# A change to a kernel

A Trainium2 kernel in raw Bass. Each change is traced through the code before it is run; then its result is given, and at the end why.

## The inputs

The reference program's inputs, by name, type and shape:

~~~text
L0_attn_x: float32 [8, 512, 128]
L0_attn_ln_g: float32 [128]
L0_attn_ln_b: float32 [128]
L0_attn_Wq: float32 [128, 128]
L0_attn_bq: float32 [128]
L0_attn_Wk: float32 [128, 128]
L0_attn_bk: float32 [128]
L0_attn_Wv: float32 [128, 128]
L0_attn_bv: float32 [128]
L0_attn_Wp: float32 [128, 128]
L0_attn_Wo: float32 [128, 128]
L0_attn_bo: float32 [128]
L0_attn_u_bias: float32 [16, 8]
L0_attn_v_bias: float32 [16, 8]
L0_ffn_rW: float32 [128, 8]
L0_ffn_rb: float32 [8]
L0_ffn_W1: float32 [8, 128, 512]
L0_ffn_b1: float32 [8, 512]
L0_ffn_W2: float32 [8, 512, 128]
L0_ffn_b2: float32 [8, 128]
L0_ffn_sW1: float32 [2, 128, 512]
L0_ffn_sb1: float32 [2, 512]
L0_ffn_sW2: float32 [2, 512, 128]
L0_ffn_sb2: float32 [2, 128]
L0_c: float32 [8, 128]
L0_wmod: float32 [128, 768]
L1_attn_Wq: float32 [128, 128]
L1_attn_Wk: float32 [128, 128]
L1_attn_Wv: float32 [128, 128]
L1_attn_Wo: float32 [128, 128]
L1_attn_lq1: float32 [8]
L1_attn_lk1: float32 [8]
L1_attn_lq2: float32 [8]
L1_attn_lk2: float32 [8]
L1_ffn_router_w: float32 [8, 128]
L1_ffn_router_b: float32 [8]
L1_ffn_w1: float32 [8, 128, 512]
L1_ffn_b1: float32 [8, 512]
L1_ffn_w2: float32 [8, 512, 128]
L1_ffn_b2: float32 [8, 128]
L1_ffn_gamma: float32 [128]
L1_ffn_beta: float32 [128]
L1_c: float32 [8, 128]
L1_wmod: float32 [128, 768]
~~~

## The kernel

This version passes the check below. Parts that the changes do not touch are left out, as marked.

~~~python
import math
from contextlib import ExitStack
import concourse.bass as bass
from concourse import mybir
F32 = mybir.dt.float32
BF16 = mybir.dt.bfloat16
ALU = mybir.AluOpType
ACT = mybir.ActivationFunctionType
AX_X = mybir.AxisListType.X
P = 128
B = 8
S = 512
D = 128
NB = S // P
HG = 4
GH = 4
DH = 8
NG = B * HG
PARTS = 6
KC = PARTS * DH
KM = 64
# ... lines 22 to 28 left out
SCALE = DH ** -0.5
# ... lines 30 to 36 left out
def build(nc, a, out):
    with ExitStack() as ctx:
        def sb(name, shape, dt=F32, scope=ctx):
            return scope.enter_context(nc.sbuf_tensor(name, shape, dt))
# ... lines 41 to 44 left out
        qs_d = dram("qs_d", [NG, KC, GH * S], BF16)
        qv_d = dram("qv_d", [NG, KC, GH * S], BF16)
        ks_d = dram("ks_d", [NG, KC, GH * S], BF16)
        ws_d = dram("ws_d", [HG, KC, GH * 2 * P], BF16)
        vx_d = dram("vx_d", [NG, P, NB * GH * 32])
# ... lines 50 to 52 left out
        o_d = dram("o_d", [NG, 32, GH, S])
        nm_d = dram("nm_d", [NG, GH, S], BF16)
        qs1_d = dram("qs1_d", [NG, KC, GH * S], BF16)
        ks1_d = dram("ks1_d", [NG, KC, GH * S], BF16)
        vx1_d = dram("vx1_d", [NG, P, NB * GH * 32])
        x1t_d = dram("x1t_d", [B, P, S])
        o1_d = dram("o1_d", [NG, GH, 32, S])
        mod_d = dram("mod_d", [2, B, P, 6])
        ident = sb("ident", [P, P])
        identb = sb("identb", [P, P], BF16)
# ... lines 63 to 101 left out
        bank = [ctx.enter_context(nc.psum_tensor(n, [P, S], F32))
# ... lines 103 to 117 left out
        S_DVE = ["eps", "ones", "bias_u", "bias_v", "bias_sh", "identb", "masks", "pe_hi", "pe_lo", "silu_1p", "silu_r", "silu",
# ... lines 119 to 146 left out
        def setup_sp(sp):
            for dst, src in const_loads:
                sp.dma_start(dst, src).then_inc(load_const, 16)
            for dst, src in ffn_loads:
                sp.dma_start(dst, src).then_inc(load_ffn, 16)
# ... lines 152 to 161 left out
        def setup_v(v):
# ... lines 163 to 169 left out
            vec_e.tensor_copy(identb[:, :], ident[:, :]).then_inc(setup_dve, 1)
# ... lines 171 to 179 left out
            vec_e.tensor_tensor(silu_b[:, :], silu_a[:, :], ct[:, :, :].rearrange("p l b -> p (l b)"),
                                ALU.mult).then_inc(setup_dve, 1)
# ... lines 182 to 191 left out
            vec_e.tensor_scalar(g_t, gates, 0.0, 2.0, ALU.is_ge, ALU.mult).then_inc(setup_dve, 1)
            vec_e.scalar_tensor_tensor(out=g_s, in0=gates, scalar=-1.0, in1=gates, op0=ALU.mult,
# ... lines 194 to 197 left out
            vec_e.scalar_tensor_tensor(out=gates, in0=g_t, scalar=-1.0, in1=g_s, op0=ALU.add,
                                       op1=ALU.mult).then_inc(setup_dve, 1)
            for i in range(2):
                vec_e.tensor_tensor(lam_t[:, 8 + i * DH:8 + (i + 1) * DH], lam_in[:, 2 * i * DH:(2 * i + 1) * DH],
                                    lam_in[:, (2 * i + 1) * DH:(2 * i + 2) * DH], ALU.mult).then_inc(setup_dve, 1)
# ... lines 203 to 213 left out
            vec_e.scalar_tensor_tensor(out=lam(6), in0=lam(5), scalar=-1.0, in1=lam(5), op0=ALU.mult,
# ... lines 215 to 220 left out
            vec_e.tensor_tensor(lam(7), lam_out[:, 0:1], lam_out[:, 0:1], ALU.mult).then_inc(setup_dve, 1)
            vec_e.tensor_tensor(lam_out[:, 1:2], lam_out[:, 0:1], lam(5), ALU.mult).then_inc(setup_dve, 1)
            v.wait_ge(setup_dve, sat(S_DVE, "lam_sq"))
            vec_e.tensor_scalar(lam_out[:, 2:3], lam(7), SQUARE_SUM_LIMIT / 16, None, ALU.mult).then_inc(setup_dve, 1)
            vec_e.tensor_scalar(lam_out[:, 3:4], lam(7), EPS, 1e-19, ALU.mult, ALU.max).then_inc(setup_dve, 1)
            v.wait_ge(setup_pe, sat(S_PE, "lam"))
            vec_e.tensor_copy(lam_cols[:, :], bank[1][:, 0:4]).then_inc(setup_dve, 1)
            src = wpt
            for i in range(3):
                vec_e.tensor_copy(wp_part[i][:, :], src[:, :]).then_inc(setup_dve, 1)
                if i < 2:
                    v.wait_ge(setup_dve, sat(S_DVE, f"wp{i + 1}"))
                    vec_e.tensor_tensor(wp_rest[:, :], src[:, :], wp_part[i][:, :], ALU.subtract).then_inc(setup_dve, 1)
                    v.wait_ge(setup_dve, sat(S_DVE, f"wr{i + 1}"))
                src = wp_rest
            v.wait_ge(load_ffn, 16 * len(ffn_loads))
            vec_e.tensor_scalar(down_b2[:, :], down_b[:, :], 2.0, None, ALU.mult).then_inc(setup_dve, 1)
# ... lines 238 to 245 left out
        def setup_a(act):
            act.wait_ge(load_const, 16 * len(const_loads))
            nc.scalar.activation(silu_a[:, :], ct[:, :, :].rearrange("p l b -> p (l b)"), ACT.Exp,
                                 scale=-1.0).then_inc(setup_act, 1)
# ... lines 250 to 268 left out
        qs = [sb(f"qs{i}", [KM + 1, GH, S], BF16, heads_scope) for i in range(2)]
        ks = [sb(f"ks{i}", [KM + 1, GH, S], BF16, heads_scope) for i in range(2)]
        qvs = [sb(f"qvs{i}", [KC, GH, S], BF16, heads_scope) for i in range(2)]
        wps = [sb(f"wps{i}", [KC, GH, 2 * P], BF16, heads_scope) for i in range(2)]
# ... lines 273 to 294 left out
        def one(ap, b):
            return ap[b] if isinstance(b, int) else ap[bass.ds(b, 1)].squeeze(0)
        def groups(ap, b):
            return ap[HG * b:HG * (b + 1)] if isinstance(b, int) else ap[bass.ds(HG * b, HG)]
        def store_stack(sp, dst, b, parts, order, done):
            for slot in range(PARTS):
                sp.dma_start(groups(dst, b)[:, slot * DH:(slot + 1) * DH].rearrange("g d (h n) -> g (d h) n", h=GH),
# ... lines 302 to 304 left out
        class Count:
            def __init__(self, name):
                self.sem, self.credit = sem(name), CREDIT
                counts.append(self)
            def at(self, value):
                return value + self.credit
# ... lines 311 to 314 left out
            def at(self, step, b):
                return self.credit * (b + 1) + self.steps.index(step) + 1
        class Layernorm:
# ... lines 318 to 322 left out
            def mean(self, src, pe_steps):
                nc.tensor.matmul(self.stat[:, :], mean_w[:, :], src[:, :], start=True, stop=True).then_inc(pe_steps.sem, 1)
# ... lines 325 to 335 left out
            def exp(self, act, tag, b, act_steps):
                act.wait_ge(act_steps.sem, act_steps.at(f"{tag}_log", b))
                nc.scalar.activation(self.rstd[:, :], self.log_var[:, :], ACT.Exp, scale=-0.5).then_inc(act_steps.sem, 1)
# ... lines 339 to 341 left out
            def center(self, v, tag, b, src, pe_steps, dve_steps):
                v.wait_ge(pe_steps.sem, pe_steps.at(f"{tag}_mean", b))
                nc.vector.tensor_tensor(self.centered[:, :], src[:, :], self.stat[:, :], ALU.subtract).then_inc(dve_steps.sem, 1)
            def norm(self, v, tag, b, act_steps, dve_steps):
                v.wait_ge(act_steps.sem, act_steps.at(f"{tag}_rstd", b))
                nc.vector.tensor_tensor(self.normed[:, :], self.centered[:, :], self.rstd[:, :], ALU.mult).then_inc(dve_steps.sem, 1)
            def affine(self, v, tag, b, dst, mul, add, dve_steps):
                v.wait_ge(dve_steps.sem, dve_steps.at(f"{tag}_norm", b))
                nc.vector.tensor_scalar(dst[:, :], self.normed[:, :], mul, add, ALU.mult, ALU.add).then_inc(dve_steps.sem, 1)
        ln0 = Layernorm("ln0_", bank[6])
        ln1 = Layernorm("ln1_", bank[7])
        def split_part(queue, eng, i, src, parts, remainder, steps, tag, b):
            if i:
                src = remainder
                queue.wait_ge(steps.sem, steps.at(f"{tag}_r{i}", b))
            eng.tensor_tensor(parts[i][:, :], src[:, :], ones_col[:, :].broadcast_to([P, S]), ALU.mult).then_inc(steps.sem, 1)
            if i < 2:
                queue.wait_ge(steps.sem, steps.at(f"{tag}_{i + 1}", b))
                eng.tensor_tensor(remainder[:, :], src[:, :], parts[i][:, :], ALU.subtract).then_inc(steps.sem, 1)
        def split(queue, eng, src, parts, remainder, steps, tag, b):
            for i in range(3):
                split_part(queue, eng, i, src, parts, remainder, steps, tag, b)
# ... lines 364 to 391 left out
        def proj_sp(sp):
            def load_x(b):
                sp.wait_ge(p0_pe.sem, p0_pe.at("x_t", b - 1))
                sp.dma_start(x_tok[:, :, :], one(x_v, b)).then_inc(x_loaded.sem, 16)
            def load_mod(b):
                sp.wait_ge(p0_dve.sem, p0_dve.at("a_mod", b - 1))
                sp.dma_start(modv[:, :], one(mod_d[0], b)).then_inc(mod_loaded.sem, 16)
            def store_x(b):
                sp.wait_ge(p0_dve.sem, p0_dve.at("x_t", b))
                sp.dma_start(one(xt_d, b), xt[:, :]).then_inc(xt_stored.sem, 16)
            def stage2(b):
                sp.wait_ge(p2_act.sem, p2_act.at("v_x", b))
                sp.dma_start(one(vt_d, b), vt[:, :]).then_inc(v_stored.sem, 16)
# ... lines 405 to 407 left out
                sp.dma_start(one(ed_d, b), edge[:, :]).then_inc(edge_stored.sem, 16)
# ... lines 409 to 414 left out
            def body(adaln_of, _, project_of):
# ... lines 416 to 426 left out
            with sp.Fori(PROJ_STAGES - 1, B - 1) as t:
# ... lines 428 to 433 left out
        def proj_v(v):
# ... lines 435 to 445 left out
            def biases(b):
# ... lines 447 to 454 left out
                ve.tensor_tensor(edge_prod[:, 0:S - 1], qu[:, 0:S - 1], kt[:, 1:S], ALU.mult).then_inc(p2_dve.sem, 1)
# ... lines 456 to 492 left out
            with v.Fori(PROJ_STAGES - 1, B) as t:
# ... lines 494 to 496 left out
        def proj_pool(g):
            with g.Fori(0, B) as b:
# ... lines 499 to 501 left out
        def proj_a(act):
# ... lines 503 to 534 left out
            with act.Fori(PROJ_STAGES - 1, B) as t:
# ... lines 536 to 538 left out
        def proj_t(pe):
# ... lines 540 to 589 left out
            with pe.Fori(PROJ_STAGES - 1, B) as t:
# ... lines 591 to 593 left out
        def layer0_heads():
# ... lines 595 to 619 left out
            def init_buffers(v):
# ... lines 621 to 627 left out
                for i in range(2):
                    nc.vector.memset(ks[i][KM:KM + 1, :, :], 1.0).then_inc(heads_init, 1)
            def g_of(r, par):
                return 2 * r + par
            def load_pos(sp, g, r, par):
                sp.dma_start(qvs[par][:, :, :].rearrange("k h n -> k (h n)"), one(qv_d, g)).then_inc(pos_loaded[par].sem, 16)
                sp.dma_start(wps[par][:, :, :].rearrange("k h n -> k (h n)"),
                             one(ws_d, g % HG)).then_inc(pos_loaded[par].sem, 16)
            def load_qk(sp, g, par):
                sp.dma_start(qs[par][0:KC].rearrange("k h n -> k (h n)"), one(qs_d, g)).then_inc(qk_loaded[par].sem, 16)
                sp.dma_start(ks[par][0:KC].rearrange("k h n -> k (h n)"), one(ks_d, g)).then_inc(qk_loaded[par].sem, 16)
            def load_val(sp, g, par):
                sp.dma_start(val[par][:, :, :, :].rearrange("p t h d -> p (t h d)"), one(vx_d, g)).then_inc(val_loaded[par].sem, 16)
            def send_max(sp, g, par):
                sp.wait_ge(neg_max_ready.sem, neg_max_ready.at(g + 1))
                for h in range(GH):
                    sp.dma_start(qs[par][KM:KM + 1, h, :], neg_max[32 * h:32 * h + 1, :]).then_inc(neg_max_sent.sem, 16)
                sp.dma_start(one(nm_d, g), neg_max[0:P:32, :]).then_inc(neg_max_sent.sem, 16)
            def sp_group(sp, g, par, nxt):
                if nxt is not None:
# ... lines 648 to 650 left out
                    if not (isinstance(gn, int) and gn + 1 >= NG):
# ... lines 652 to 658 left out
            def store(sp, g):
# ... lines 660 to 662 left out
                sp.dma_start(one(o_d, g).rearrange("r h n -> h r n"), out_sb[:, :]).then_inc(out_stored.sem, 16)
            def sp_all(sp):
# ... lines 665 to 672 left out
                with sp.Fori(1, NG // 2 - 1) as r:
                    sp_group(sp, g_of(r, 0), 0, (g_of(r, 1), r, 1))
                    sp_group(sp, g_of(r, 1), 1, (g_of(r + 1, 0), r + 1, 0))
                sp_group(sp, NG - 2, 0, (NG - 1, NG // 2 - 1, 1))
                sp_group(sp, NG - 1, 1, None)
                store(sp, NG - 1)
                sp.wait_ge(out_stored.sem, out_stored.at(16 * NG))
                sp.wait_ge(neg_max_sent.sem, neg_max_sent.at(n_sent * NG))
# ... lines 681 to 688 left out
            def pe_max(pe, n, r, par, h, ib):
                item = n_rot + h * NB + ib
                dst = max_bank[item % 2]
# ... lines 692 to 694 left out
                i0 = ib * P
                q_blk = qs[par][0:KC, h, i0:i0 + P]
# ... lines 697 to 701 left out
                nc.tensor.matmul(dst[:, :], q_blk, ks[par][0:KC, h, :], start=True, stop=False, skip_group_check=True)
                if ib < NB - 1:
                    nc.tensor.matmul(dst[:, i0 + P:S], a_hi[par][:, h, i0 + 1:i0 + P + 1], pe_hi[:, i0 + P:S],
                                     start=False, stop=False, skip_group_check=True)
                    nc.tensor.matmul(dst[:, i0 + P:i0 + P + 1], identb[:, :], corner, start=False, stop=False,
                                     skip_group_check=True)
                nc.tensor.matmul(dst[:, 0:i0 + P], a_hi[par][:, h, i0:i0 + P], pe_hi[:, S:S + i0 + P],
                                 start=False, stop=False, skip_group_check=True)
                nc.tensor.matmul(dst[:, i0:i0 + P], identb[:, :], mask_low, start=False, stop=True,
                                 skip_group_check=True).then_inc(max_ready.sem, 1)
                dia = maxdiag_bank[:, i0:i0 + P]
                nc.tensor.matmul(dia, q_blk, ks[par][0:KC, h, i0:i0 + P], start=True, stop=False)
                nc.tensor.matmul(dia, a_hi[par][:, h, i0 + 1:i0 + P + 1], pe_hi[:, i0:i0 + P], start=False, stop=False)
                mm = nc.tensor.matmul(dia, identb[:, :], mask_up, start=False, stop=True)
                if ib == NB - 1:
                    mm.then_inc(diag_ready.sem, 1)
            def pe_max_rows(pe, n):
                pe.wait_ge(max_padded.sem, max_padded.at(n + 1))
                pe.wait_ge(neg_max_ready.sem, neg_max_ready.at(n))
                for ib in range(NB):
                    mm = nc.tensor.matmul(maxdiag_bank[:, ib * P:(ib + 1) * P], max_pad[:, ib, :], identb[:, :],
                                          start=True, stop=True)
                mm.then_inc(max_turned.sem, 1)
            def pe_exp(pe, g, par, jb, h):
                u = jb * GH + h
                dst = exp_bank[u % 2]
                j0 = jb * P
                k_blk = ks[par][:, h, j0:j0 + P]
# ... lines 730 to 732 left out
                def position(out_ap, table, cols, stop=False):
                    for pe_part, a_part in ((pe_hi, a_hi), (pe_hi, a_lo), (pe_lo, a_hi)):
                        mm = nc.tensor.matmul(out_ap, pe_part[:, table + j0:table + j0 + P], a_part[par][:, h, cols],
                                              start=False, stop=False, skip_group_check=True)
                    return mm
                nc.tensor.matmul(dst[:, :], k_blk, qs[par][:, h, :], start=True, stop=False, skip_group_check=True)
                if jb:
                    position(dst[:, 0:j0], 0, slice(1, j0 + 1))
                    nc.tensor.matmul(dst[:, j0 - 1:j0], identb[:, :], corner_t, start=False, stop=False, skip_group_check=True)
                position(dst[:, j0:S], S, slice(j0, S))
                nc.tensor.matmul(dst[:, j0:j0 + P], identb[:, :], mask_t_low, start=False, stop=True,
                                 skip_group_check=True).then_inc(exp_ready.sem, 1)
# ... lines 745 to 747 left out
                nc.tensor.matmul(dia, k_blk, qs[par][:, h, j0:j0 + P], start=True, stop=False, skip_group_check=True)
                position(dia, 0, slice(j0 + 1, j0 + P + 1))
                mm = nc.tensor.matmul(dia, identb[:, :], mask_t_up, start=False, stop=True, skip_group_check=True)
                if h == GH - 1:
                    mm.then_inc(expdiag_ready.sem, 1)
            def pe_pv(pe, g, r, par, jb):
# ... lines 754 to 757 left out
                for h in range(GH):
                    nc.tensor.matmul(out_bank[32 * h:32 * h + 32, :], val[par][:, jb, h, :], prob[jb % 2][:, h, :],
                                     start=(jb == 0), stop=False, skip_group_check=True)
                pe.wait_ge(expdiag_used.sem, expdiag_used.at(NB * g + jb + 1))
                for h in range(GH):
                    mm = nc.tensor.matmul(out_bank[32 * h:32 * h + 32, jb * P:(jb + 1) * P], val[par][:, jb, h, :],
                                          prob_diag[jb % 2][:, h, :], start=False, stop=(jb == NB - 1),
                                          skip_group_check=True)
# ... lines 766 to 783 left out
            def pe_all(pe):
# ... lines 785 to 789 left out
                with pe.Fori(1, NG // 2 - 1) as r:
                    pe_group(pe, g_of(r, 0), r, 0, (g_of(r, 1), r, 1))
                    pe_group(pe, g_of(r, 1), r, 1, (g_of(r + 1, 0), r + 1, 0))
                pe_group(pe, NG - 2, NG // 2 - 1, 0, (NG - 1, NG // 2 - 1, 1))
                pe_group(pe, NG - 1, NG // 2 - 1, 1, None)
                pe_pv(pe, NG - 1, None, 1, NB - 1)
            def dve_rotations(v, n):
                for h in range(GH):
                    for k, (dst, table) in enumerate(((rot_c, rot_cos), (rot_s, rot_sin))):
# ... lines 799 to 801 left out
                        nc.vector.tensor_tensor(dst[h % 2][:, :], max_bank[k][:, :], table[:, :],
                                                ALU.mult).then_inc(max_used.sem, 1)
            def dve_maxima(v, n):
# ... lines 805 to 819 left out
                nc.vector.tensor_scalar(neg_max[:, :], maxdiag_bank[:, :], -1.0, None, ALU.mult).then_inc(neg_max_ready.sem, 1)
# ... lines 821 to 832 left out
            def dve_all(v):
# ... lines 834 to 839 left out
                with v.Fori(1, NG // 2 - 1) as r:
                    dve_group(v, g_of(r, 0), (g_of(r, 1), r, 1))
                    dve_group(v, g_of(r, 1), (g_of(r + 1, 0), r + 1, 0))
                dve_group(v, NG - 2, (NG - 1, NG // 2 - 1, 1))
                dve_group(v, NG - 1, None)
                dve_out(v, NG - 1)
# ... lines 846 to 858 left out
            def pool_all(g):
                g.wait_ge(heads_init, n_init)
                pool_prepare(g, 0, 0)
                with g.Fori(0, NG // 2 - 1) as r:
                    pool_prepare(g, g_of(r, 1), 1)
                    pool_prepare(g, g_of(r + 1, 0), 0)
                pool_prepare(g, NG - 1, 1)
            def act_group(act, g):
                for jb in range(NB):
                    for h in range(GH):
# ... lines 869 to 872 left out
                        nc.scalar.activation(prob[jb % 2][:, h, :], exp_bank[u % 2][:, :], ACT.Exp,
                                             scale=SCALE).then_inc(exp_used.sem, 1)
                    act.wait_ge(expdiag_ready.sem, expdiag_ready.at(NB * g + jb + 1))
                    nc.scalar.activation(prob_diag[jb % 2][:, :, :].rearrange("p h n -> p (h n)"),
                                         expdiag_bank[jb % 2][:, :], ACT.Exp, scale=SCALE).then_inc(expdiag_used.sem, 1)
            def act_all(act):
                with act.Fori(0, NG) as g:
# ... lines 880 to 936 left out
        def three_stages(eng, stage1, stage2, both):
            stage1(0)
            both(0, 1, None)
            with eng.Fori(1, B - 1) as b:
# ... lines 941 to 943 left out
        def ffn_sp(sp):
            def loads(b):
# ... lines 946 to 949 left out
                for hg in range(HG):
                    sp.dma_start(negm[32 * hg:32 * hg + 32, :], groups(nm_d, b)[hg].unsqueeze(0).broadcast_to([DH, GH, S])
                                 ).then_inc(merge_loaded.sem, 16)
                sp.dma_start(edge_in[:, :], one(ed_d, b)).then_inc(merge_loaded.sem, 16)
                sp.dma_start(v_next[:, 0:S - 1], one(vt_d, b)[:, 1:S]).then_inc(merge_loaded.sem, 16)
                sp.dma_start(xt[:, :], one(xt_d, b)).then_inc(merge_loaded.sem, 16)
                sp.wait_ge(f1_dve.sem, f1_dve.at("keep_mod", b - 1))
                sp.dma_start(modv[:, :], one(mod_d[0], b)).then_inc(mod0_loaded.sem, 16)
            def send_weights(b):
                sp.wait_ge(f1_dve.sem, f1_dve.at("w_t", b))
                sp.dma_start(one(w_d, b), w_t[:, :]).then_inc(w_sent.sem, 16)
            def spread_weights(b):
                sp.wait_ge(w_sent.sem, w_sent.at(16 * (b + 1)))
                sp.wait_ge(f2_dve.sem, f2_dve.at("x2", b - 1))
                sp.dma_start(w_all[:, :, :], one(w_d, b).partition_broadcast(P)).then_inc(w_spread.sem, 16)
            def load_mod1(b):
                sp.wait_ge(f3_dve.sem, f3_dve.at("d_mod", b - 1))
                sp.dma_start(modn[:, :], one(mod_d[1], b)).then_inc(mod1_loaded.sem, 16)
            def store_x2(b):
                sp.wait_ge(f2_dve.sem, f2_dve.at("x2", b))
                sp.dma_start(one(x1t_d, b), x2[:, :]).then_inc(x2_stored.sem, 16)
# ... lines 971 to 999 left out
        def ffn_v(v):
            ve = nc.vector
            def merge(b):
                v.wait_ge(merge_loaded.sem, merge_loaded.at(merge_dmas * (b + 1)))
                ve.scalar_tensor_tensor(out=new_max[:, :], in0=negm[:, :], scalar=-1.0, in1=edge_in[:, :],
                                        op0=ALU.mult, op1=ALU.max).then_inc(f1_dve.sem, 1)
                v.wait_ge(f1_dve.sem, f1_dve.at("new_max", b))
                ve.scalar_tensor_tensor(out=arg[:, 0, :], in0=negm[:, :], scalar=-1.0, in1=new_max[:, :],
                                        op0=ALU.mult, op1=ALU.subtract).then_inc(f1_dve.sem, 1)
                ve.tensor_tensor(arg[:, 1, :], edge_in[:, :], new_max[:, :], ALU.subtract).then_inc(f1_dve.sem, 1)
            def merged(b):
                v.wait_ge(f1_act.sem, f1_act.at("w_b", b))
                ve.tensor_tensor(num[:, :], num[:, :], wgt[:, 0, :], ALU.mult).then_inc(f1_dve.sem, 1)
                ve.tensor_tensor(head[:, :], v_next[:, :], wgt[:, 1, :], ALU.mult).then_inc(f1_dve.sem, 1)
# ... lines 1014 to 1018 left out
                ve.tensor_tensor(head[:, :], num[:, :], new_max[:, :], ALU.mult).then_inc(f1_dve.sem, 1)
            def residual1(b):
                v.wait_ge(f1_pe.sem, f1_pe.at("attn", b))
                v.wait_ge(mod0_loaded.sem, mod0_loaded.at(16 * (b + 1)))
                ve.tensor_scalar(new_max[:, :], bank[6][:, :], col["bo"], modv[:, GA:GA + 1], ALU.add,
                                 ALU.mult).then_inc(f1_dve.sem, 1)
# ... lines 1025 to 1029 left out
            def router(b):
# ... lines 1031 to 1035 left out
                ve.tensor_tensor(raw[:, :, :], logits[:, :, :], top[:, :].unsqueeze(2).broadcast_to([P, NB, NE]),
                                 ALU.subtract).then_inc(f1_dve.sem, 1)
                other = logits[:, :, :].unsqueeze(2).broadcast_to([P, NB, NE, NE])
                this = logits[:, :, :].unsqueeze(3).broadcast_to([P, NB, NE, NE])
# ... lines 1040 to 1044 left out
                ve.tensor_tensor(eq_v, eq_v, tie_low[:, :].unsqueeze(1).broadcast_to([P, NB, NE * NE]),
                                 ALU.mult).then_inc(f1_dve.sem, 1)
# ... lines 1047 to 1054 left out
                ve.tensor_tensor(w_tok[:, :, :], raw[:, :, :], rank[:, :, :], ALU.mult).then_inc(f1_dve.sem, 1)
# ... lines 1056 to 1060 left out
                ve.tensor_tensor(w_tok[:, :, :], w_tok[:, :, :], top[:, :].unsqueeze(2).broadcast_to([P, NB, NE]),
                                 ALU.mult).then_inc(f1_dve.sem, 1)
# ... lines 1063 to 1086 left out
            def shared(b):
# ... lines 1088 to 1090 left out
                ve.tensor_scalar(moe[:, :], bank[4][:, :], sh_bias[:, :], 1.0 / NSH, ALU.add, ALU.mult).then_inc(f2_dve.sem, 1)
            def weigh(b, i):
# ... lines 1093 to 1096 left out
                ve.tensor_tensor(term[i % 2][:, :], bank[4 + i % 2][:, :], w_all[:, EXPERTS[i], :],
                                 ALU.mult).then_inc(weighted.sem, 1)
            def residual2(b):
                v.wait_ge(summed.sem, summed.at(NE * (b + 1)))
                v.wait_ge(x2_stored.sem, x2_stored.at(16 * b))
                ve.scalar_tensor_tensor(out=x2[:, :], in0=moe[:, :], scalar=mod_kept[:, GB:GB + 1], in1=x1_kept[:, :],
                                        op0=ALU.mult, op1=ALU.add).then_inc(f2_dve.sem, 1)
# ... lines 1104 to 1175 left out
        def ffn_pool(g):
            def den_merge(b):
                g.wait_ge(f1_act.sem, f1_act.at("w_b", b))
                nc.gpsimd.tensor_tensor(den[:, :], den[:, :], wgt[:, 0, :], ALU.mult).then_inc(f1_pool.sem, 1)
# ... lines 1180 to 1207 left out
        def ffn_a(act):
            def merge(b):
                for i, name in enumerate(("arg_a", "arg_b")):
                    act.wait_ge(f1_dve.sem, f1_dve.at(name, b))
                    nc.scalar.activation(wgt[:, i, :], arg[:, i, :], ACT.Exp, scale=SCALE).then_inc(f1_act.sem, 1)
# ... lines 1213 to 1221 left out
            def values(b):
                act.wait_ge(f3_pe.sem, f3_pe.at("v_x", b))
                act.wait_ge(v1_stored.sem, v1_stored.at(16 * b))
                for t in range(NB):
                    src = bank[7][:, t * P:(t + 1) * P].rearrange("p (g h d) -> p g h d", g=HG, h=2)
                    for x in range(2):
                        last_copy = nc.scalar.copy(vx1[:, :, t, x:GH:2, 0:2 * DH], src)
# ... lines 1229 to 1299 left out
                                     start=True, stop=False)
                    mm = nc.tensor.matmul(bank[6][:, t * NE:(t + 1) * NE], ones_row[:, :], rows[:, P:P + NE],
                                          start=False, stop=True)
                mm.then_inc(f1_pe.sem, 1)
            def turn_weights(b):
                pe.wait_ge(f1_dve.sem, f1_dve.at("w_tok", b))
                for t in range(NB):
                    mm = nc.tensor.transpose(bank[6][0:NE, t * P:(t + 1) * P], w_tok[:, t, :], ident[:, :])
                mm.then_inc(f1_pe.sem, 1)
            def mean_d(b):
                pe.wait_ge(f2_dve.sem, f2_dve.at("x2", b))
                pe.wait_ge(f3_act.sem, f3_act.at("v_x", b - 1))
                ln1.mean(x2, f3_pe)
            def project_q(b):
                pe.wait_ge(f3_dve.sem, f3_dve.at("d_mod", b))
                nc.tensor.matmul(bank[7][:, :], w1w[:, 0:P], h2[:, :], start=True, stop=True).then_inc(f3_pe.sem, 1)
            def project_k(b):
                pe.wait_ge(f3_dve.sem, f3_dve.at("q", b))
                nc.tensor.matmul(bank[7][:, :], w1w[:, P:2 * P], h2[:, :], start=True, stop=True).then_inc(f3_pe.sem, 1)
            def project_v(b):
                pe.wait_ge(f3_dve.sem, f3_dve.at("k", b))
                for t in range(NB):
                    mm = nc.tensor.matmul(bank[7][:, t * P:(t + 1) * P], h2[:, t * P:(t + 1) * P], w1w[:, 2 * P:3 * P],
                                          start=True, stop=True)
                mm.then_inc(f3_pe.sem, 1)
            def stage1(b):
                project_out(b)
                mean_c(b)
                ln0.var(pe, "c", b, f1_act, f1_pe)
                router(b)
                turn_weights(b)
            def both(b, ahead, behind):
                pe.wait_ge(f1_dve.sem, f1_dve.at("h_lo", b))
                up(b, 0)
                up(b, 1)
                if behind is not None:
                    mean_d(behind)
                for i in range(NX):
                    if 1 <= i < NX - 1:
                        up(b, i + 1)
                    if i == 1 and behind is not None:
                        ln1.var(pe, "d", behind, f3_act, f3_pe)
                    if i == 3 and behind is not None:
                        project_q(behind)
                    if i == 4 and behind is not None:
                        project_k(behind)
                    if i == 4 and ahead is not None:
                        project_out(ahead)
                    if i == 5 and ahead is not None:
                        mean_c(ahead)
                    if i == 5 and behind is not None:
                        project_v(behind)
                    if i == 6 and ahead is not None:
                        ln0.var(pe, "c", ahead, f1_act, f1_pe)
                    if i == 8 and ahead is not None:
                        router(ahead)
                    down(b, i)
                if ahead is not None:
                    turn_weights(ahead)
            def last(b):
                mean_d(b)
                ln1.var(pe, "d", b, f3_act, f3_pe)
                project_q(b)
                project_k(b)
                project_v(b)
            three_stages(pe, stage1, last, both)
# ... lines 1366 to 1389 stand in the diff
        h1_copied = Count("h1_copied")
        h1_stored = Count("h1_stored")
        UNITS = NB * GH
        def following(g, k, r):
            if isinstance(g, int) and g + 1 >= NG:
                return None
            return g + 1, (k + 1) % H1_BUFS, r + (k + 1) // H1_BUFS
# ... lines 1397 to 1403 stand in the diff
                sp.dma_start(one(o1_d, g), out_sb1[:, :]).then_inc(h1_stored.sem, 16)
# ... lines 1405 to 1410 stand in the diff
                for k in range(H1_BUFS):
                    group(H1_BUFS * r + k, k, r)
            for k in range(H1_BUFS):
                group(NG - H1_BUFS + k, k, NG // H1_BUFS - 1)
            sp.wait_ge(h1_stored.sem, h1_stored.at(16 * NG))
        def h1_t(pe):
            def max_unit(n, k, r, m):
                h, ib = m // NB, m % NB
                dst = max_bank[m % 2]
                if m == 0:
# ... lines 1421 to 1433 stand in the diff
                mm.then_inc(h1_turned.sem, 1)
            def exp_unit(g, k, u):
# ... lines 1436 to 1446 stand in the diff
            def values(g, k, jb):
                pe.wait_ge(h1_exp_used.sem, h1_exp_used.at(UNITS * g + GH * (jb + 1)))
                if jb == 0:
                    pe.wait_ge(h1_copied.sem, h1_copied.at(g))
                j0 = jb * P
                for h in range(GH):
                    mm = nc.tensor.matmul(out_bank[32 * h:32 * h + 32, j0:S], val_h1[k][:, jb, h, :],
                                          prob_h1[jb % 2][:, h, j0:S], start=(jb == 0), stop=(jb == NB - 1),
                                          skip_group_check=True)
                mm.then_inc(h1_pv_done.sem, 1)
            def group(g, k, r, first=False):
                ahead = following(g, k, r)
# ... lines 1459 to 1465 stand in the diff
                    if s == 1 and not first:
# ... lines 1467 to 1473 stand in the diff
                max_unit(0, 0, 0, m)
            turn_maxima(0)
            for k in range(H1_BUFS):
                group(k, k, 0, first=(k == 0))
            with pe.Fori(1, NG // H1_BUFS - 1) as r:
                for k in range(H1_BUFS):
                    group(H1_BUFS * r + k, k, r)
            r = NG // H1_BUFS - 1
            for k in range(H1_BUFS):
                group(H1_BUFS * r + k, k, r)
            values(NG - 1, H1_BUFS - 1, NB - 1)
        def h1_v(v):
            ve = nc.vector
            def row_maxima(n, h):
                for ib in range(NB):
                    m = h * NB + ib
                    v.wait_ge(h1_max_ready.sem, h1_max_ready.at(UNITS * n + m + 1))
                    ve.tensor_reduce(row_max1[:, h, ib:ib + 1], max_bank[m % 2][:, 0:(ib + 1) * P], AX_X,
# ... lines 1492 to 1501 stand in the diff
                ve.tensor_copy(out_sb1[:, :], out_bank[:, :]).then_inc(h1_copied.sem, 1)
            def group(g, k, r, first=False):
                ahead = following(g, k, r)
                if ahead is not None:
                    row_maxima(ahead[0], 0)
                if not first:
                    sums(g - 1)
                if ahead is not None:
# ... lines 1510 to 1520 stand in the diff
            for k in range(H1_BUFS):
                group(k, k, 0, first=(k == 0))
            with v.Fori(1, NG // H1_BUFS - 1) as r:
                for k in range(H1_BUFS):
                    group(H1_BUFS * r + k, k, r)
            r = NG // H1_BUFS - 1
            for k in range(H1_BUFS):
# ... lines 1528 to 1534 stand in the diff
                        act.wait_ge(h1_pv_done.sem, h1_pv_done.at(NB * g + jb - 1))
# ... lines 1536 to 1541 stand in the diff
        num2, den2 = [tsb(f"num2_{i}", [P, S]) for i in range(2)], [tsb(f"den2_{i}", [P, S]) for i in range(2)]
        rec2 = [tsb(f"rec2_{i}", [P, S]) for i in range(2)]
        diff, diff_normed, limited = tsb("diff", [P, S]), tsb("diff_normed", [P, S]), tsb("limited", [P, S])
        x3, x3_kept, x4 = tsb("x3", [P, S]), tsb("x3_kept", [P, S]), tsb("x4", [P, S])
        modt, modt_out = tsb("modt", [P, 6]), tsb("modt_out", [P, 6])
        h3 = tsb("h3", [P, S])
        act_hid = tsb("act_hid", [P, HC, S])
        ffn_out, final = tsb("ffn_out", [P, S]), tsb("final", [P, S])
        out_tok = tsb("out_tok", [P, NB, D])
        ln2 = Layernorm("ln2_", bank[4], tail_scope)
        tail_scope.close()
        den_loaded, num_loaded = Count("den_loaded"), Count("num_loaded")
        x1_loaded, modt_loaded, modt_out_loaded = Count("x1_loaded"), Count("modt_loaded"), Count("modt_out_loaded")
        out_done = Count("out_done")
        t0_dve = Steps("t0_dve", "r_0", "r_1", "n_0", "n_1", "diff")
        t1_dve = Steps("t1_dve", "o_limit", "o_norm")
        t1_act = Steps("t1_act", "o_square", "o_log", "o_rstd")
        t1_pe = Steps("t1_pe", "o_var")
        t2_dve = Steps("t2_dve", "x3", "e_center", "e_norm", "e_mod")
        t2_act = Steps("t2_act", "e_square", "e_log", "e_rstd")
        t2_pe = Steps("t2_pe", "attn", "e_mean", "e_var")
        t3_dve = Steps("t3_dve", "keep_x3", "y", "f_center", "f_norm", "f_mod", "x4")
        t3_act = Steps("t3_act", "relu0", "relu1", "relu2", "relu3", "f_square", "f_log", "f_rstd")
        t4_act, t4_pe = Steps("t4_act", "out"), Steps("t4_pe", "out")
        t3_pe = Steps("t3_pe", "up0", "up1", "up2", "up3", "down", "f_mean", "f_var")
        out_v = out.rearrange("b (t p) d -> b p t d", p=P)
        TAIL_STAGES = 5
        def tail_sp(sp):
            def load_sums(b):
                sp.wait_ge(t0_dve.sem, t0_dve.at("diff", b - 1))
                og = groups(o1_d, b)
                for x in range(2):
                    sp.dma_start(den2[x][:, :], og[:, x:GH:2, 2 * DH:4 * DH]).then_inc(den_loaded.sem, 16)
                for x in range(2):
                    sp.dma_start(num2[x][:, :], og[:, x:GH:2, 0:2 * DH]).then_inc(num_loaded.sem, 16)
            def load_residual(b):
                sp.wait_ge(t2_dve.sem, t2_dve.at("x3", b - 1))
                sp.dma_start(xt[:, :], one(x1t_d, b)).then_inc(x1_loaded.sem, 16)
                sp.wait_ge(t2_dve.sem, t2_dve.at("e_mod", b - 1))
                sp.dma_start(modt[:, :], one(mod_d[1], b)).then_inc(modt_loaded.sem, 16)
            def load_gate(b):
                sp.wait_ge(t3_dve.sem, t3_dve.at("x4", b - 1))
                sp.dma_start(modt_out[:, :], one(mod_d[1], b)).then_inc(modt_out_loaded.sem, 16)
            def store(b):
                sp.wait_ge(t4_act.sem, t4_act.at("out", b))
                sp.dma_start(one(out_v, b), out_tok[:, :, :]).then_inc(out_done.sem, 16)
            def body(merge_of, norm_of, _, expert_of, out_of):
                if expert_of is not None:
                    load_gate(expert_of)
                if merge_of is not None:
                    load_sums(merge_of)
                if out_of is not None:
                    store(out_of)
                if norm_of is not None:
                    load_residual(norm_of)
            for t in range(TAIL_STAGES - 1):
                body(*elements(t, TAIL_STAGES))
            with sp.Fori(TAIL_STAGES - 1, B) as t:
                body(*elements(t, TAIL_STAGES))
            for t in range(B, B + TAIL_STAGES - 1):
                body(*elements(t, TAIL_STAGES))
            sp.wait_ge(out_done.sem, out_done.at(16 * B))
        def tail_v(v):
            ve = nc.vector
            def inverse(b, x):
                v.wait_ge(den_loaded.sem, den_loaded.at(32 * (b + 1)))
                ve.reciprocal(rec2[x][:, :], den2[x][:, :]).then_inc(t0_dve.sem, 1)
            def merge(b):
                v.wait_ge(num_loaded.sem, num_loaded.at(32 * (b + 1)))
                v.wait_ge(t0_dve.sem, t0_dve.at("r_0", b))
                ve.scalar_tensor_tensor(out=num2[0][:, :], in0=num2[0][:, :], scalar=lam_cols[:, 0:1],
                                        in1=rec2[0][:, :], op0=ALU.mult, op1=ALU.mult).then_inc(t0_dve.sem, 1)
                v.wait_ge(t0_dve.sem, t0_dve.at("r_1", b))
                ve.tensor_tensor(num2[1][:, :], num2[1][:, :], rec2[1][:, :], ALU.mult).then_inc(t0_dve.sem, 1)
                v.wait_ge(t0_dve.sem, t0_dve.at("n_1", b))
                v.wait_ge(t1_dve.sem, t1_dve.at("o_norm", b - 1))
                ve.scalar_tensor_tensor(out=diff[:, :], in0=num2[1][:, :], scalar=lam_cols[:, 1:2], in1=num2[0][:, :],
                                        op0=ALU.mult, op1=ALU.add).then_inc(t0_dve.sem, 1)
            def diff_norm(b):
                v.wait_ge(t1_act.sem, t1_act.at("o_rstd", b))
                ve.scalar_tensor_tensor(out=limited[:, :], in0=bank[4][:, :], scalar=lam_cols[:, 2:3],
                                        in1=ln2.rstd[:, :], op0=ALU.is_lt, op1=ALU.mult).then_inc(t1_dve.sem, 1)
                v.wait_ge(t1_dve.sem, t1_dve.at("o_limit", b))
                v.wait_ge(t2_pe.sem, t2_pe.at("attn", b - 1))
                ve.scalar_tensor_tensor(out=diff_normed[:, :], in0=diff[:, :], scalar=1.0 - LAMBDA_INIT,
                                        in1=limited[:, :], op0=ALU.mult, op1=ALU.mult).then_inc(t1_dve.sem, 1)
            def residual3(b):
# ... lines 1629 to 1632 left out
                ve.scalar_tensor_tensor(out=x3[:, :], in0=bank[6][:, :], scalar=modt[:, GA:GA + 1], in1=xt[:, :],
                                        op0=ALU.mult, op1=ALU.add).then_inc(t2_dve.sem, 1)
# ... lines 1635 to 1649 left out
            def residual4(b):
# ... lines 1651 to 1653 left out
                ve.scalar_tensor_tensor(out=x4[:, :], in0=final[:, :], scalar=modt_out[:, GB:GB + 1],
                                        in1=x3_kept[:, :], op0=ALU.mult, op1=ALU.add).then_inc(t3_dve.sem, 1)
            def body(merge_of, norm_of, project_of, expert_of, _):
# ... lines 1657 to 1681 left out
            with v.Fori(TAIL_STAGES - 1, B) as t:
# ... lines 1683 to 1685 left out
        def tail_a(act):
# ... lines 1687 to 1694 left out
            def body(_, norm_of, project_of, expert_of, out_of):
# ... lines 1696 to 1720 left out
            with act.Fori(TAIL_STAGES - 1, B) as t:
# ... lines 1722 to 1724 left out
        def tail_t(pe):
# ... lines 1726 to 1750 left out
            def body(_, norm_of, project_of, expert_of, out_of):
# ... lines 1752 to 1774 left out
            with pe.Fori(TAIL_STAGES - 1, B) as t:
# ... lines 1776 to 1780 left out
        def _(sp):
# ... lines 1782 to 1793 left out
        def _(pe):
# ... lines 1795 to 1806 left out
        def _(v):
# ... lines 1808 to 1819 left out
        def _(g):
# ... lines 1821 to 1830 left out
        def _(act):
# ... lines 1832 to 1842 left out
def shape_constants():
# ... lines 1844 to 1859 left out
    group, head = i // 32, i % GH
    e = np.arange(NE)
    return {
        "c_ident": np.eye(P, dtype=f32), "c_masks": masks.astype(f32),
        "c_mean": np.full((P, P), 1.0 / D, f32),
        "c_headones": ((group[:, None] == group) & (head[:, None] == head)).astype(f32),
# ... lines 1866 to 1913 left out
~~~

## The check

Each version is built for the chip and then run in the instruction-level simulator with its race detector on. The run must end, and the outputs must be finite and agree with the reference within bounds. A version can fail by a data race, a semaphore race, a deadlock, NaN or inf, wrong values, a read of memory that it has not written, or a refusal by the build. The simulator fills memory that was never written with NaN and refuses most reads of bytes that still belong to an earlier tile.

## Change 1, to the kernel above

~~~diff
--- before.py
+++ after.py
@@ -1366,24 +1366,23 @@
         H1_BUFS = 4
         EXP_BANKS = 4
         h1_scope = ExitStack()
-        q_h1 = [sb(f"q_h1{i}", [KC, GH, S], BF16, h1_scope) for i in range(H1_BUFS)]
-        k_h1 = [sb(f"k_h1{i}", [KC, GH, S], BF16, h1_scope) for i in range(H1_BUFS)]
+        q_h1 = [sb(f"q_h1{i}", [KM + GH, GH, S], BF16, h1_scope) for i in range(H1_BUFS)]
+        k_h1 = [sb(f"k_h1{i}", [KM + GH, GH, S], BF16, h1_scope) for i in range(H1_BUFS)]
         val_h1 = [sb(f"val_h1{i}", [P, NB, GH, 32], F32, h1_scope) for i in range(H1_BUFS)]
         prob_h1 = [sb(f"prob_h1{i}", [P, GH, S], F32, h1_scope) for i in range(2)]
-        head_row = sb("head_row", [P, GH, P], BF16, h1_scope)
         row_max1 = sb("row_max1", [P, GH, NB], F32, h1_scope)
         max_pad1 = sb("max_pad1", [P, NB, P], BF16, h1_scope)
-        neg_max1 = [sb(f"neg_max1{i}", [P, S], BF16, h1_scope) for i in range(2)]
         out_sb1 = sb("out_sb1", [P, S], F32, h1_scope)
         h1_scope.close()
         h1_init = sem("h1_init")
-        H1_INIT = 2 + GH
+        H1_INIT = 1 + H1_BUFS * (2 + GH)
         h1_loaded = [Count(f"h1_loaded{i}") for i in range(H1_BUFS)]
         h1_max_ready = Count("h1_max_ready")
         h1_max_used = Count("h1_max_used")
         h1_padded = Count("h1_padded")
         h1_turned = Count("h1_turned")
-        h1_neg_max = Count("h1_neg_max")
+        h1_neg_v = Count("h1_neg_v")
+        h1_neg_a = Count("h1_neg_a")
         h1_exp_ready = Count("h1_exp_ready")
         h1_exp_used = Count("h1_exp_used")
         h1_pv_done = Count("h1_pv_done")
@@ -1397,7 +1396,7 @@
         def h1_sp(sp):
             def load(g, k):
                 for dst, src in ((q_h1, qs1_d), (k_h1, ks1_d)):
-                    sp.dma_start(dst[k][:, :, :].rearrange("k h n -> k (h n)"), one(src, g)).then_inc(h1_loaded[k].sem, 16)
+                    sp.dma_start(dst[k][0:KC].rearrange("k h n -> k (h n)"), one(src, g)).then_inc(h1_loaded[k].sem, 16)
                 sp.dma_start(val_h1[k][:, :, :, :].rearrange("p t h d -> p (t h d)"), one(vx1_d, g)).then_inc(h1_loaded[k].sem, 16)
             def group(g, k, r):
                 sp.wait_ge(h1_copied.sem, h1_copied.at(g + 1))
@@ -1405,6 +1404,7 @@
                 if not isinstance(g, int):
                     sp.wait_ge(h1_pv_done.sem, h1_pv_done.at(NB * (g + 1)))
                     load(g + H1_BUFS, k)
+            sp.wait_ge(h1_init, H1_INIT)
             for k in range(H1_BUFS):
                 load(k, k)
             with sp.Fori(0, NG // H1_BUFS - 1) as r:
@@ -1421,13 +1421,14 @@
                     pe.wait_ge(h1_loaded[k].sem, h1_loaded[k].at(48 * (r + 1)))
                 pe.wait_ge(h1_max_used.sem, h1_max_used.at(UNITS * n + m - 1))
                 i0, w = ib * P, (ib + 1) * P
-                nc.tensor.matmul(dst[:, 0:w], q_h1[k][:, h, i0:w], k_h1[k][:, h, 0:w], start=True, stop=False,
+                nc.tensor.matmul(dst[:, 0:w], q_h1[k][0:KC, h, i0:w], k_h1[k][0:KC, h, 0:w], start=True, stop=False,
                                  skip_group_check=True)
                 nc.tensor.matmul(dst[:, i0:w], identb[:, :], mask_low, start=False, stop=True,
                                  skip_group_check=True).then_inc(h1_max_ready.sem, 1)
             def turn_maxima(n):
                 pe.wait_ge(h1_padded.sem, h1_padded.at(n + 1))
-                pe.wait_ge(h1_neg_max.sem, h1_neg_max.at(n))
+                pe.wait_ge(h1_neg_v.sem, h1_neg_v.at(n))
+                pe.wait_ge(h1_neg_a.sem, h1_neg_a.at(n))
                 for ib in range(NB):
                     mm = nc.tensor.matmul(bank[6][:, ib * P:(ib + 1) * P], max_pad1[:, ib, :], identb[:, :],
                                           start=True, stop=True)
@@ -1436,11 +1437,11 @@
                 jb, h = u // GH, u % GH
                 dst, j0 = bank[u % EXP_BANKS], (u // GH) * P
                 if u == 0:
-                    pe.wait_ge(h1_neg_max.sem, h1_neg_max.at(g + 1))
+                    pe.wait_ge(h1_neg_v.sem, h1_neg_v.at(g + 1))
+                if u == 2:
+                    pe.wait_ge(h1_neg_a.sem, h1_neg_a.at(g + 1))
                 pe.wait_ge(h1_exp_used.sem, h1_exp_used.at(UNITS * g + u - EXP_BANKS + 1))
                 nc.tensor.matmul(dst[:, j0:S], k_h1[k][:, h, j0:j0 + P], q_h1[k][:, h, j0:S], start=True, stop=False,
-                                 skip_group_check=True)
-                nc.tensor.matmul(dst[:, j0:S], head_row[:, h, :], neg_max1[k % 2][:, j0:S], start=False, stop=False,
                                  skip_group_check=True)
                 nc.tensor.matmul(dst[:, j0:j0 + P], identb[:, :], mask_t_low, start=False, stop=True,
                                  skip_group_check=True).then_inc(h1_exp_ready.sem, 1)
@@ -1459,7 +1460,7 @@
                 m = 0
                 for s in range(UNITS):
                     if ahead is not None:
-                        for _ in range(min(2 - s % 2, UNITS - m)):
+                        for _ in range(min(2, UNITS - m)):
                             max_unit(*ahead, m)
                             m += 1
                     exp_unit(g, k, s)
@@ -1467,7 +1468,7 @@
                         values(g - 1, (k - 1) % H1_BUFS, NB - 1)
                     if s % GH == 1 and s > GH:
                         values(g, k, s // GH - 1)
-                    if s == 13 and ahead is not None:
+                    if s == 9 and ahead is not None:
                         turn_maxima(ahead[0])
             pe.wait_ge(h1_init, H1_INIT)
             for m in range(UNITS):
@@ -1492,10 +1493,11 @@
                                      ALU.max).then_inc(h1_max_used.sem, 1)
             def negatives(n, k):
                 v.wait_ge(h1_max_used.sem, h1_max_used.at(UNITS * (n + 1)))
-                ve.tensor_copy(max_pad1[:, :, 0:P:32].rearrange("p t h -> p h t"), row_max1[:, :, :]).then_inc(h1_padded.sem, 1)
+                ve.tensor_copy(max_pad1[:, :, KM:KM + GH].rearrange("p t h -> p h t"), row_max1[:, :, :]).then_inc(h1_padded.sem, 1)
                 v.wait_ge(h1_turned.sem, h1_turned.at(n + 1))
                 v.wait_ge(h1_exp_ready.sem, h1_exp_ready.at(UNITS * (n - 1) + 1))
-                ve.tensor_scalar(neg_max1[k % 2][:, :], bank[6][:, :], -1.0, None, ALU.mult).then_inc(h1_neg_max.sem, 1)
+                ve.tensor_scalar(q_h1[k][KM:KM + GH, 0:2, :], bank[6][KM:KM + GH, :].unsqueeze(1).broadcast_to([GH, 2, S]),
+                                 -1.0, None, ALU.mult).then_inc(h1_neg_v.sem, 1)
             def sums(g):
                 v.wait_ge(h1_pv_done.sem, h1_pv_done.at(NB * (g + 1)))
                 v.wait_ge(h1_stored.sem, h1_stored.at(16 * g))
@@ -1510,11 +1512,15 @@
                     for h in range(1, GH):
                         row_maxima(ahead[0], h)
                     negatives(ahead[0], ahead[1])
-            ve.memset(head_row[:, :, :], 0.0).then_inc(h1_init, 1)
             ve.memset(max_pad1[:, :, :], 0.0).then_inc(h1_init, 1)
-            v.wait_ge(h1_init, 2)
-            for h in range(GH):
-                ve.memset(head_row[32 * h:32 * h + 1, h, :], 1.0).then_inc(h1_init, 1)
+            for k in range(H1_BUFS):
+                ve.memset(q_h1[k][:, :, :], 0.0).then_inc(h1_init, 1)
+                ve.memset(k_h1[k][:, :, :], 0.0).then_inc(h1_init, 1)
+            v.wait_ge(h1_init, 1 + 2 * H1_BUFS)
+            for k in range(H1_BUFS):
+                for h in range(GH):
+                    ve.tensor_copy(k_h1[k][KM:KM + GH, h, :],
+                                   identb[KM:KM + GH, KM + h:KM + h + 1].broadcast_to([GH, S])).then_inc(h1_init, 1)
             for h in range(GH):
                 row_maxima(0, h)
             negatives(0, 0)
@@ -1528,7 +1534,13 @@
                 group(H1_BUFS * r + k, k, r)
             sums(NG - 1)
         def h1_a(act):
-            with act.Fori(0, NG) as g:
+            def negatives(n, k):
+                act.wait_ge(h1_turned.sem, h1_turned.at(n + 1))
+                nc.scalar.activation(q_h1[k][KM:KM + GH, 2:GH, :],
+                                     bank[6][KM:KM + GH, :].unsqueeze(1).broadcast_to([GH, GH - 2, S]), ACT.Copy,
+                                     scale=-1.0).then_inc(h1_neg_a.sem, 1)
+            def group(g, k, r):
+                ahead = following(g, k, r)
                 for u in range(UNITS):
                     jb, h = u // GH, u % GH
                     if h == 0:
@@ -1536,6 +1548,15 @@
                     act.wait_ge(h1_exp_ready.sem, h1_exp_ready.at(UNITS * g + u + 1))
                     nc.scalar.activation(prob_h1[jb % 2][:, h, jb * P:S], bank[u % EXP_BANKS][:, jb * P:S], ACT.Exp,
                                          scale=SCALE).then_inc(h1_exp_used.sem, 1)
+                    if u == 9 and ahead is not None:
+                        negatives(ahead[0], ahead[1])
+            act.wait_ge(h1_init, H1_INIT)
+            negatives(0, 0)
+            with act.Fori(0, NG // H1_BUFS - 1) as r:
+                for k in range(H1_BUFS):
+                    group(H1_BUFS * r + k, k, r)
+            for k in range(H1_BUFS):
+                group(NG - H1_BUFS + k, k, NG // H1_BUFS - 1)
         tail_scope = ExitStack()
         def tsb(name, shape, dt=F32):
             return sb(name, shape, dt, tail_scope)
~~~

### Trace

1. The hunks in order.
   - Buffers: `q_h1`, `k_h1` grow from KC=48 to KM+GH=68 partitions. `head_row` and `neg_max1` go. `H1_INIT` becomes 1+4*6=25. `h1_neg_max` splits into `h1_neg_v` and `h1_neg_a`.
   - `h1_sp`: loads write `[0:KC]`; a wait on `h1_init` precedes the first loads.
   - `h1_t`: `max_unit` reads `[0:KC]`; `turn_maxima` waits on both new counts; `exp_unit` drops the `head_row` matmul and contracts over 68 rows, with waits at u==0 and u==2.
   - PE `group`: two max units per step; `turn_maxima` moves from s==13 to s==9.
   - `h1_v`: maxima are padded to columns 64..67; the vector engine writes heads 0,1 of `q_h1[k]` rows 64..67; init memsets and the k-row one-hots are new.
   - `h1_a`: ScalarE writes heads 2,3 of the same rows after u==9; the loop is unrolled by 4.

2. Space. Partition-axis growth from 48 to 68 takes no more bytes per partition. `head_row` (1024 B) and two `neg_max1` (1024 B each) are freed. Space closes.

3. Init count. `max_pad1` memset is 1, `q_h1`/`k_h1` memsets are 8, the copies 16: 25 = H1_INIT. The intermediate wait is 1+8=9, reached exactly when all memsets are done. SP, PE and ACT wait for 25. `h1_init` only climbs. This closes.

4. One-hot rows. `k_h1[k][64:68, h, :]` takes `identb[64:68, 64+h]` broadcast, so row 64+j is 1 where j==h. `identb` comes from setup. Start partition 64 is a quadrant start, 4 partitions lie inside it. In `exp_unit`, rows 64..67 contribute sum_j delta(j,h)*q[64+j,h,i] = q[64+h,h,i]. Rows 48..63 are zero on both sides by memset. Is every head of q's row 64+h given its own max? The copy puts `row_max1[p,h,t]` into `max_pad1[p,t,64+h]`; shapes after the rearrange are [p,h,t] on both sides. The turn matmul gives `bank[6][c, t*P+i]` = `max_pad1[i,t,c]`, so row 64+h is head h's maxima. DVE broadcasts all four rows to heads 0,1, ACT to heads 2,3. The value is right, in bf16 as before.

5. Operand legality. The DVE `tensor_scalar` has PSUM input [4,2,512] with a middle step 0 and a bf16 SBUF output. Source and destination start at partition 64. ACT's output `q_h1[k][64:68, 2:4, :]` matches [4,2,512] from `broadcast_to([GH, GH-2, S])`. `ACT.Copy` with scale -1.0 and no bias argument uses an immediate. The matmul contraction over 68 partitions starts at 0. `mask_t_low` and `identb` are unchanged. Legal.

6. PSUM collision: DVE and ACT both read `bank[6]` rows 64..67 after `h1_turned`. DVE waits on `h1_turned.at(n+1)` and `h1_exp_ready.at(UNITS*(n-1)+1)`. ACT waits on `h1_turned.at(n+1)`. For n=0 the exp wait is satisfied, as `at(-15)`, so both can start as soon as the turn finishes. Nothing orders one read after the other: no wait on `h1_neg_v` in ACT, none on `h1_neg_a` in DVE. The Trainium skill's PSUM page says that two engines on one bank and 32-partition quadrant collide even read against read, with ScalarE-read and VectorE-read measured to raise the error and return wrong data. Both reads are 1024 elements long, bank 6, quadrant 2, same instant.

7. Does anything incidentally separate them? For n=0: ACT executes `act.wait_ge(h1_init, H1_INIT)` then waits on the turn. DVE issues the pad copy, then waits on the turn. Both release on the same increment. For later n, ACT reaches `negatives` after its exp of u==9, while PE turns after s==9's exp unit, so ACT and DVE can again both be waiting. `max_unit`'s and `exp_unit`'s waits concern PE only. No line separates them. Whether the check counts two reads in one bank as a conflict is the remaining question; its wording names a PSUM bank conflict among data races, and the chip rule covers reads.

8. Is such a pair already present in passing code? In `h1_a` and `h1_v`, ACT reads `bank[0..3]`; the max banks are defined in omitted lines, as is `out_bank`. No same-bank pair is visible in printed lines, so nothing shows that the rule is waived.

9. PE schedule. Two max units per step put all 16 done at s=7. `h1_max_used` wait for m is 16n+m-1, and DVE's `row_maxima(ahead,0)` covers m 0..3, then `sums(g-1)`, then the rest. `sums(g-1)` needs `h1_pv_done` at 4g, whose last `values(g-1,..,3)` is issued at s==1. PE at s=0 issues m=0,1; at s=1 m=2,3, exp 1, then values. m=3 needs used 16n+2, produced by the reduction of m=1. At s=2, m=4 needs used 16n+3 and m=5 needs 16n+4, the latter after `sums`; `sums` needs values issued at s==1. No cycle.

10. Turn at s==9. It needs `h1_padded.at(n+1)`, after all 16 maxima: issued by s=7. It needs `h1_neg_a.at(n)`, the previous group's ACT copy, placed after u==9 of group g-1, which precedes. ACT's `negatives` after u==9 needs the turn, issued after exp 9 and `values(g,1)` at s==9, which needs exp_used through u=7: done. At s=10 onward PE needs exp_used through u=6 and up, while ACT waits on the turn; PE issues the turn before. No deadlock.

11. Overwriting `q_h1[k]` rows 64..67 for n=4 (k=0): the last reader is exp of group 0. DVE waits for exp_ready 16*3+1, past group 0. ACT has waited for exp_ready through 16*3+10. Reads are over. The DMA reload touches only `[0:48]`, and the init memsets end before the SP load. `h1_max_used` ordering of PE's overwrite of `max_pad1` is served by DVE's turn wait before the next copy.

12. Waits at u==0 and u==2: heads 0,1 need V, heads 2,3 need A, and later jb follow. `bank[6]` rewrite waits for both. Count balance: each is one per group, 32 total, matching `at(n+1)`. Prior phase: ACT's early arrival is gated by `h1_init`, whose memsets follow on DVE; whether scopes are separated by a barrier is in left-out lines.

13. Weighing. Arithmetic, counts, order and deadlock all close. The one fault found is step 6: two unordered readers, VectorE and ScalarE, in bank 6 quadrant 2, released by the same `h1_turned` increment from group 0. It is met on the first group on any schedule that lets both start together. The forecast is a PSUM bank conflict reported as a data race, with some doubt whether the detector counts read against read.

Verdict before the run: it fails with a data race (chance of passing: 42 in 100).

### Result

The version failed with a data race.

~~~text
PsumBankConflict: PSUM bank conflict (core 0): DVE READ(maxdiag) and the earlier Activation READ(maxdiag) both use PSUM bank 6, partitions 64-95, and nothing orders them: the earlier instruction is Activation instruction #1198 and engine DVE is only synchronized with Activation instructions through #1197.
Prior Instruction I-12158 : ACT Activation wait:S[h1_turned]>=17 out=[dt.bfloat16@q_h10_set+132096:[[2048, 4], [1, 1024]]] in=[dt.float32@maxdiag_set+32768:[[512, 4], [0, 2], [1, 512]], 0, -1, 0] func=ActivationFunctionType.Copy  update:S[h1_neg_a]++1
Current Instruction I-9754 : DVE TensorScalarPtr wait:S[h1_exp_ready]>=1 out=[dt.bfloat16@q_h10_set+131072:[[2048, 4], [1, 1024]]] in=[dt.float32@maxdiag_set+32768:[[512, 4], [0, 2], [1, 512]], -1] op0=AluOpType.mult reverse0=False op1=AluOpType.bypass reverse1=False apply_transpose=False is_tensor_scalar_addr=False is_scalar_tensor_tensor=False is_tensor_tensor_scan=False negate_second_output=False  update:S[h1_neg_v]++1
~~~

## Trying a fix

Step 6 found this fault. Activation I-12158 waits for `h1_turned`, and DVE I-9754 reads bank 6, partitions 64-95, with no wait on #1198, group 0's `h1_neg_a` copy. A repair that keeps both reads in this bank and quadrant must order the two readers; a wait in ScalarE's `negatives` leaves VectorE free to start the next maxima.

~~~diff
--- before.py
+++ after.py
@@ -1537,4 +1537,5 @@
             def negatives(n, k):
                 act.wait_ge(h1_turned.sem, h1_turned.at(n + 1))
+                act.wait_ge(h1_neg_v.sem, h1_neg_v.at(n + 1))
                 nc.scalar.activation(q_h1[k][KM:KM + GH, 2:GH, :],
                                      bank[6][KM:KM + GH, :].unsqueeze(1).broadcast_to([GH, GH - 2, S]), ACT.Copy,
~~~

ScalarE now reads bank 6 only after VectorE's copy for the same n, and the next turn waits for both counts, so every pair is ordered. The new risk is a deadlock: VectorE's copy needs the turn after exp unit 9 and the first exp of group n-1, neither of which needs ScalarE beyond unit 9. No count changes. A second fault in the new layout or in left-out phase lines remains possible. Chance of passing: 88 in 100.

The patched version passed the check.

The run confirms that the added wait closes the reported conflict without a deadlock; the patched version was not run on a chip. It cures the fault and keeps the split. It gives up the overlap of the two copies. A wait on `h1_neg_a` in VectorE's `negatives` is another place, untested. The forecast's "the turn after exp unit 9" fails for n = 0: `turn_maxima(0)` precedes every exp unit.

## Why change 1 failed

The rule is in the Trainium skill's PSUM page: two engines may not access one bank and quadrant at once, reads against reads included. In the first kernel VectorE alone read the turned maxima from `bank[6]`, into `neg_max1`, and PE waited for `h1_neg_max` before the next turn.

A chip would be harmed where the reads overlap: that page reports `PSUM_COLLISION` and wrong data for a ScalarE read with a VectorE read. This kernel on a chip: not run.

The trace in hindsight. Step 6 decided it, and step 7 rightly found nothing ordering the pair. The "same instant" of step 6 is too strong: the message shows only that nothing orders the reads.

Step 9 is false in "the latter after `sums`": m=5 waits for 16n+4, which the four reductions of `row_maxima(ahead[0], 0)` supply before `sums`; the first to need more is m=6, with 16n+5.

Step 11 is false in "PE's overwrite of `max_pad1`": VectorE's `tensor_copy` writes it, and PE reads it.

Step 7 is false in "its wording names a PSUM bank conflict among data races": the check as printed lists a data race and a semaphore race and does not mention PSUM banks.

The doubt in steps 7 and 13 is settled: the checker counts read against read. Steps 8 and 12 touched left-out lines, the bank definitions and any barrier between phases. Step 10's deadlock argument holds for the patched version too, which ran to its end with the extra wait.

To carry over. When a change splits the evacuation of one PSUM bank between ScalarE and VectorE, check for a wait that orders the two engines' reads in each shared 32-partition quadrant; a common wait on the producing matmul does not order them.
